# Two-layer transformer: ALiBi multi-query attention, then rotary grouped-query attention and SwiGLU

A Trainium2 kernel in raw Bass, and a series of changes to it. Each change is traced through the code, then its result is given.

The kernel runs two transformer layers on four batches of 256 tokens, with X and the accumulator `acc` held in SBUF as eight row tiles. Most fp32 matrix products are made from a high and a low F32R part by `split_product`; Pool or ScalarE writes the high part, Pool or the Vector subtracts it to get the low part, and the PE multiplies them into eight PSUM banks. Layer 1 walks eight head groups by four batches in `over_groups`, and in the last group it already normalises and turns batches 0 and 1 for the SwiGLU, which then walks `FT` = 11 weight tiles through two slots `raw[n]` and `w[n]`. Every engine has its own program, and only semaphore counts order one engine against another. SBUF is reused between the phases, so the SwiGLU weight loads wait for `room`, the last query projection of the attention.

## The inputs

The reference program's inputs, by name, type and shape:

~~~text
L0_attn_hidden_states: float32 [4, 256, 512]
L0_attn_Wq: float32 [512, 512]
L0_attn_Wkv: float32 [512, 32]
L0_attn_Wo: float32 [512, 512]
L0_ffn_W: float32 [512, 512]
L0_ffn_bias: float32 [512]
L0_ffn_A: float32 [16, 16, 512]
L0_ffn_Bf: float32 [16, 512, 16]
L0_ffn_coeffs: float32 [16]
L0_ffn_scales: float32 [16]
L1_attn_Wq: float32 [4096, 512]
L1_attn_Wk: float32 [1024, 512]
L1_attn_Wv: float32 [1024, 512]
L1_attn_Wo: float32 [512, 4096]
L1_ffn_W_gate: float32 [1376, 512]
L1_ffn_W_up: float32 [1376, 512]
L1_ffn_W_down: float32 [512, 1376]
~~~

## The kernel

This version passes the check below. Parts that the changes do not touch are left out, as marked.

~~~python
from contextlib import ExitStack
import numpy as np
import concourse.bass as bass
from concourse import mybir
F32 = mybir.dt.float32
F32R = mybir.dt.float32r
F16 = mybir.dt.float16
BF16 = mybir.dt.bfloat16
ALU = mybir.AluOpType
ACT = mybir.ActivationFunctionType
P = 128
NB, TB = 4, 256
BT = TB // P
NT = NB * BT
D = 512
KD = D // P
EPS = 1e-5
MASKED = -1e32
H0, HD0 = 32, 16
HPT = P // HD0
SC0 = HD0 ** -0.5
SLOTS = 4
PROB_SCALE = 2.0 ** 15
NEXP, RANK = 16, 16
ER = NEXP * RANK // P
NG, HG, HD1 = 8, 4, 128
SC1 = HD1 ** -0.5
QW = HG * HD1
GW = QW + 2 * HD1
F = 1376
FT = (F + P - 1) // P
SW = P + 2 * P
def alibi_slopes(n):
    start = 2.0 ** (-2.0 ** (-(np.log2(n) - 3)))
    return np.array([start ** (i + 1) for i in range(n)], dtype=np.float32)
def rope_tables():
    theta, factor, high, low, orig = 500000.0, 8.0, 4.0, 1.0, 1024
# ... lines 38 to 45 left out
    cos, sin = np.cos(freqs), np.sin(freqs)
    return (np.concatenate([cos, cos]).astype(np.float32),
            np.concatenate([-sin, sin]).astype(np.float32))
def constants():
    q, c = np.arange(P)[:, None], np.arange(2 * P)[None, :]
    hidden = np.where(c - P > q, np.float32(MASKED), np.float32(0))
    cos, sin = rope_tables()
    return {
        "ident": np.eye(P, dtype=np.float32),
        "causal": hidden.astype(np.float32),
# ... lines 56 to 59 left out
def stand_apart(engine):
    engine.nop(nofuse=True)
class Norm:
# ... lines 63 to 72 left out
    def moments(self, dve, b, source, apart=False):
# ... lines 74 to 82 left out
        dve.tensor_scalar(self.var_eps[:, :], self.mv[:, :, 1], EPS, None, ALU.add)\
           .then_inc(self.var_ready, 1)
    def inverse(self, pool, b, minus_half):
        pool.wait_ge(self.var_ready, b + 1)
        pool.tensor_tensor(self.rstd[:, :], self.var_eps[:, :], minus_half, ALU.pow)\
            .then_inc(self.rstd_ready, 1)
    def apply(self, dve, b, source, target):
# ... lines 90 to 93 left out
def split_product(pe, out, left, right, first, last):
    (lh, ll), (rh, rl) = left, right
    pe.matmul(out, lh, rh, start=first, stop=False)
    pe.matmul(out, lh, rl, start=False, stop=False)
    return pe.matmul(out, ll, rh, start=False, stop=last)
def layer0(nc, dram, X, ps, consts):
    ident, minus_half, consts_in = consts["ident"], consts["minus_half"], consts["in"]
    ctx = ExitStack()
    sb = lambda name, shape, dt: ctx.enter_context(nc.sbuf_tensor(name, shape, dt))
    sem = lambda name: nc.semaphore(name).__enter__()
# ... lines 104 to 109 left out
    def weight(name, shape):
        hi = sb(f"{name}_hi", shape, F32R)
        with nc.sbuf_tensor(f"{name}_raw", shape, F32) as raw:
            pass
        return raw, (hi, sb(f"{name}_lo", shape, F32R))
    wq_raw, wq = weight("wq0", [P, KD, D])
    wo_raw, wo = weight("wo0", [P, KD, D])
# ... lines 117 to 158 left out
    LAG_T, LAG_HI, LAG_LO, LAG_V = 2, 3, 4, 5
    QG = H0 // 4
    AT = {"out": LAG_V, "oT": 6, "oT_out": 7, "wo": 8, "n2": 12, "x1": 13, "n3": 14, "a3": 15, "x1T": 16,
          "x1T_out": 17, "ffn": 20, "n4": 24, "x2": 26,
          "n1": 8, "a1": 10, "xT": 14, "xT_out": 15, "kv": 18, "kv_out": 19, "v": 20, "q0": 24, "q0_out": 26, "q1": 26, "q1_out": 28,
          "qT": (29, 30, 31, 0), "qT_out": (30, 31, 0, 1)}
    CHUNKS = 4
    MERGE = (6, 8, 10, 12)
    def q_bank(t):
        return ps[6 + t][:, :].rearrange("p (h a d) -> p h a d", h=H0, a=1).to_broadcast([P, H0, 2, HD0])
    def turned(bank):
        return ps[bank][:, :].rearrange("p (k n) -> p k n", k=KD)
    def xrow(b, t):
        return X[:, b * BT + t, :]
    def sync(sp):
        tiled = lambda name: dram[name].rearrange("(k p) n -> p k n", p=P)
        for b in range(NB):
# ... lines 176 to 189 left out
    def split_in_place(pl, raw, parts, hi_done, lo_done):
        pl.tensor_scalar(parts[0][:, :, :], raw[:, :, :], 1.0, 1.0, ALU.mult, ALU.mult).then_inc(hi_done, 1)
        pl.wait_ge(hi_done, 1)
        pl.tensor_tensor(parts[1][:, :, :], raw[:, :, :], parts[0][:, :, :].bitcast(F32), ALU.subtract)\
          .then_inc(lo_done, 1)
    def pool(pl):
        pl.wait_ge(small_in, 64)
        ln1.inverse(pl, 0, minus_half[:, 0:BT])
        for h in range(H0):
            pl.tensor_scalar(alibi[:, h, :], distance[:, :], float(slopes[h]) / SC0, 1.0, ALU.mult, ALU.mult)\
              .then_inc(alibi_done, 1)
        split_v(pl, 0)
        copy_v(pl, 0)
        ln1.inverse(pl, 1, minus_half[:, 0:BT])
        pl.wait_ge(wo_in, 16)
        split_in_place(pl, wo_raw, wo, wo_hi, wo_lo)
        pl.wait_ge(w_eff_done, KD)
        split_in_place(pl, wf_raw, wf, wf_hi, wf_lo)
        split_v(pl, 1)
        with pl.Fori(1, NB - 1) as b:
            pool_batch(pl, b, True)
        pool_batch(pl, NB - 1, False)
        for norm in (ln2, ln3, ln4):
            norm.inverse(pl, NB - 1, minus_half[:, 0:BT])
# ... lines 214 to 260 left out
    def act_xT(act, b):
        for t in range(BT):
            act.wait_ge(xT_done, b * BT + t + 1)
            act.activation(xT[0][:, :, t * P:(t + 1) * P], turned(6 + t), ACT.Copy).then_inc(xT_hi, 1)
    def act_kv(act, b):
        act.wait_ge(kv_done, b + 1)
        act.activation(vT[:, :], ps[6][0:HD0, TB:2 * TB], ACT.Copy).then_inc(vT_out, 1)
        act.activation(k_rows[0][:, :], ps[6][:, 0:TB], ACT.Copy).then_inc(k_hi, 1)
    def act_q(act, b, t):
        act.wait_ge(q_done, b * BT + t + 1)
        act.activation(q_slots[:, t, :, 0:2, :], q_bank(t), ACT.Copy).then_inc(q_hi, 1)
# ... lines 272 to 278 left out
    def act_turned(act, b, done, hi):
        for t in range(BT):
            act.wait_ge(done, b * BT + t + 1)
            act.activation(fT[0][:, :, t * P:(t + 1) * P], turned(6 + t), ACT.Copy).then_inc(hi, 1)
# ... lines 283 to 319 left out
    def lo_part(dve, hi, lo, source, ready, count, done):
        dve.wait_ge(ready, count)
        dve.tensor_tensor(lo, source, hi.bitcast(F32), ALU.subtract).then_inc(done, 1)
    def lo_in_place(dve, raw, parts, hi_done, lo_done):
        lo_part(dve, parts[0][:, :, :], parts[1][:, :, :], raw[:, :, :], hi_done, 1, lo_done)
    def vector(dve):
        dve.wait_ge(x_in[0], 16)
        ln1.moments(dve, 0, lambda t: xrow(0, t))
# ... lines 328 to 361 left out
    def dve_n1(dve, b):
        ln1.moments(dve, b, lambda t: xrow(b, t), True)
    def dve_a1(dve, b):
        dve.wait_ge(xT_done, b * BT)
        ln1.apply(dve, b, lambda t: xrow(b, t), lambda t: x_tok[:, t, :])
# ... lines 367 to 391 left out
    def dve_q(dve, b, t):
        lo_part(dve, q_slots[:, t, :, 0:2, :], q_slots[:, t, :, 2:4, :], q_bank(t), q_hi, b * BT + t + 1, q_lo)
# ... lines 394 to 406 left out
    def dve_mask(dve, b, step):
        h = step
        g = b * H0 + h
        dve.wait_ge(s_done, g + 1)
        if not past(b, 1):
            dve.wait_ge(alibi_done, h + 1)
        if past(g, 4):
            dve.wait_ge(pT_done, g - 3)
        stand_apart(dve)
        for qb, (c0, c1) in enumerate(((0, P), (P, SW))):
            dve.tensor_tensor_reduce(prob[:, h % 4, c0:c1], ps[h % 2][:, c0:c1], alibi[:, h, 2 * P - (c1 - c0):2 * P],
                                     -SC0, 3e38, ALU.add, ALU.min, neg_max[:, h % 4, qb:qb + 1]).then_inc(masked, 1)
# ... lines 419 to 431 left out
    def dve_fT(dve, b, hi, lo):
        for t in range(BT):
            lo_part(dve, fT[0][:, :, t * P:(t + 1) * P], fT[1][:, :, t * P:(t + 1) * P], turned(6 + t), hi, b * BT + t + 1, lo)
# ... lines 435 to 438 left out
    def dve_n2(dve, b):
        dve.wait_ge(wo_done, b * BT + BT)
        ln2.moments(dve, b, lambda t: ps[6 + t][:, :], True)
    def dve_x1(dve, b):
        ln2.apply(dve, b, lambda t: ps[6 + t][:, :], lambda t: delta[:, t, :])
        add_delta(dve, b, ln2, x1_done)
    def dve_n3(dve, b):
        dve.wait_ge(x1_done, b * BT + BT)
        ln3.moments(dve, b, lambda t: xrow(b, t), True)
    def dve_a3(dve, b):
        dve.wait_ge(oT_done, b * BT + BT)
        ln3.apply(dve, b, lambda t: xrow(b, t), lambda t: tok[:, t, :])
# ... lines 451 to 456 left out
    def dve_x2(dve, b):
        ln4.apply(dve, b, lambda t: delta[:, t, :], lambda t: delta[:, t, :])
        add_delta(dve, b, ln4, x2_done)
    def dve_merge(dve, k):
        dve.wait_ge(adapters_done, k + 1)
        dve.tensor_tensor(wf_raw[:, k, :], ps[6 + k % 2][:, :], wf_raw[:, k, :], ALU.add).then_inc(w_eff_done, 1)
    def dve_batch(dve, b, tail, prologue):
        for step in range(H0):
# ... lines 465 to 507 left out
            if prologue and step == AT["q1_out"]:
                dve_q(dve, b + 1, 1)
    def tensor(pe):
        pe.wait_ge(consts_in, 16)
        pe_xT(pe, 0)
# ... lines 513 to 664 left out
    def pe_batch(pe, b, tail, prologue):
        for step in range(H0):
# ... lines 667 to 678 left out
            if prologue and step == AT["kv"]:
                pe_kv(pe, b + 1)
            if tail and 0 <= step - AT["ffn"] < CHUNKS:
                pe.wait_ge(wf_lo, 1)
                if prologue:
                    pe.wait_ge(k_lo, b + 2)
                    pe.wait_ge(vT_out, b + 2)
                pe_linear(pe, b - 1, wf, x1T_lo, ffn_done, step - AT["ffn"])
            for t in range(BT):
                if prologue and 0 <= step - AT[f"q{t}"] < 2:
# ... lines 689 to 692 left out
    ctx.close()
    return {"sync": sync, "pool": pool, "scalar": scalar, "vector": vector,
            "tensor": tensor, "done": x2_done, "done_count": NT}
def past(count, n):
    return not isinstance(count, int) or count >= n
def past_end(b):
    return isinstance(b, int) and b == NB
def under_way(b, step, lag):
    return past(b * H0 + step - lag, 0) and not (past_end(b) and step >= lag)
class BatchNorm:
    def __init__(self, name, sb, sem):
# ... lines 704 to 712 left out
    def moments(self, dve, use, source):
# ... lines 714 to 722 left out
        dve.tensor_scalar(self.var_eps[:, n, :], self.mv[:, n, :, 1], EPS, None, ALU.add).then_inc(self.var_ready, 1)
    def inverse(self, pool, use, minus_half):
        pool.wait_ge(self.var_ready, use + 1)
        pool.tensor_tensor(self.rstd[:, use % 2, :], self.var_eps[:, use % 2, :], minus_half[:, 0:BT], ALU.pow)\
            .then_inc(self.rstd_ready, 1)
    def apply(self, dve, use, source, target):
# ... lines 729 to 733 left out
class Stream:
# ... lines 735 to 743 left out
    def rows(self, what, b):
        return lambda t: what[:, b * BT + t, :]
    def post_moments(self, dve, rnd, b):
        self.post.moments(dve, rnd * NB + b, self.rows(self.acc, b))
    def post_apply(self, dve, rnd, b):
        self.post.apply(dve, rnd * NB + b, self.rows(self.acc, b), self.rows(self.acc, b))
    def add(self, engine, rnd, b):
        X, acc = self.X, self.acc
        for t in range(BT):
            n = b * BT + t
            engine.wait_ge(self.post.normed, rnd * NT + n + 1)
            engine.tensor_tensor(X[:, n, :], X[:, n, :], acc[:, n, :], ALU.add).then_inc(self.summed, 1)
    def pre_moments(self, dve, rnd, b):
        if rnd:
            dve.wait_ge(self.summed, b * BT + BT)
        self.pre.moments(dve, rnd * NB + b, self.rows(self.X, b))
    def pre_apply(self, dve, rnd, b):
        self.pre.apply(dve, rnd * NB + b, self.rows(self.X, b), lambda t: self.tok[:, b % 2 * BT + t, :])
# ... lines 762 to 767 left out
    def turned_tile(self, bank):
        return self.ps[bank][:, :].rearrange("p (k n) -> p k n", k=KD)
    def hi(self, act, rnd, n, bank):
        act.wait_ge(self.turned, rnd * NT + n + 1)
        act.activation(self.XT[0][:, :, n * P:(n + 1) * P], self.turned_tile(bank), ACT.Copy).then_inc(self.hi_out, 1)
# ... lines 773 to 776 left out
def layer1_attention(nc, dram, stream, XT, acc, ps, consts, room):
    ident = consts["ident"]
    ctx = ExitStack()
    sb = lambda name, shape, dt: ctx.enter_context(nc.sbuf_tensor(name, shape, dt))
    sem = lambda name: nc.semaphore(name).__enter__()
# ... lines 782 to 808 left out
    BS, BP, BO, BM = (0, 1), (2, 3), 4, (5, 6, 7)
    KC, VC, QC = 0, HD1, 2 * HD1
    half = HD1 // 2
    def heads(bank):
        return ps[bank][:, :].rearrange("p (h n) -> p h n", h=2)
    def over_pair(table):
        return table[:, :].rearrange("p (a n) -> p a n", a=1).to_broadcast([P, 2, TB])
    def over_groups(engine, step):
        for b in range(NB):
            step(0, b, b > 0, True)
        with engine.Fori(1, NG - 1) as g:
            for b in range(NB):
                step(g, b, True, True)
        for b in range(NB):
            step(NG - 1, b, True, b < NB - 1)
    def sync(sp):
        sp.wait_ge(*room)
        sp.dma_start(cos[:, :], dram["cos"]).then_inc(tables_in, 16)
# ... lines 827 to 902 left out
    U = NG * NB
    def finishing(g, b):
        return b - 2 if isinstance(g, int) and g == NG - 1 and b >= 2 else None
    def tensor(pe):
        pe.wait_ge(stream.lo_out, NT)
        pe.wait_ge(kvw_lo, 1)
# ... lines 909 to 913 left out
        def step(g, b, before, after):
            u, nb, pb = g * NB + b, (b + 1) % NB, (b - 1) % NB
            scores(pe, u, b, 0)
            scores(pe, u, b, 1)
            if before:
                prob_v(pe, u - 1, pb, 1)
            if after:
                if nb == 0:
                    pe.wait_ge(kvw_lo, g + 2)
                project_kv(pe, u + 1, nb)
            scores(pe, u, b, 2)
            scores(pe, u, b, 3)
            if after:
                if nb == 0:
                    pe.wait_ge(qw_lo, g + 2)
                project_q(pe, u + 1, nb, 0)
            turn_prob(pe, u, b, 0)
            turn_prob(pe, u, b, 1)
            if after:
                project_q(pe, u + 1, nb, 1)
                turn_v(pe, u + 1, nb)
            if before:
                wait_q_left(pe, u, after, 0)
                if pb == 0:
                    pe.wait_ge(wo_lo, g + 1)
                project_out(pe, u - 1, pb, 0)
            turn_prob(pe, u, b, 2)
            turn_prob(pe, u, b, 3)
            if before:
                wait_q_left(pe, u, after, 1)
                project_out(pe, u - 1, pb, 1)
            done = finishing(g, b)
            if done is not None:
                stream.turn(pe, 1, done * BT, BM[0])
            prob_v(pe, u, b, 0)
            if done is not None:
                pe.wait_ge(stream.lo_out, NT + done * BT + 1)
                stream.turn(pe, 1, done * BT + 1, BM[0])
# ... lines 952 to 956 left out
    def wait_q_left(pe, u, after, t):
        pe.wait_ge(q_cos, u * 2 + 3 + t if after else u * 2 + 1 + t)
# ... lines 959 to 969 left out
    def swap_halves(act, target, source, done):
        act.activation(target[0:half], source[half:HD1], ACT.Copy).then_inc(done, 1)
        act.activation(target[half:HD1], source[0:half], ACT.Copy).then_inc(done, 1)
# ... lines 973 to 979 left out
    def act_k_hi(act, u, b):
        act.wait_ge(k_added, u + 1)
        act.activation(k[b % 2][0][:, :], k_sum[:, :], ACT.Copy).then_inc(k_hi, 1)
# ... lines 983 to 987 left out
    def act_q_hi(act, u, b, p):
        act.wait_ge(q_added, u * 2 + p + 1)
        act.activation(q[b % 2][0][:, 2 * p:2 * p + 2, :], q_sum[:, :, :], ACT.Copy).then_inc(q_hi, 1)
    def act_v_hi(act, u, b):
        act.wait_ge(v_turned, u + 1)
        act.activation(v[b % 2][0][:, :, :], ps[BM[0]][:, 0:TB].rearrange("p (t n) -> p t n", t=BT), ACT.Copy).then_inc(v_hi, 1)
# ... lines 994 to 1000 left out
    def act_pT(act, u, b, h):
        act.wait_ge(pT_done, u * HG + h + 1)
        act.activation(pT[0][:, h, :], ps[BP[h % 2]][:, 0:SW], ACT.Copy).then_inc(pT_hi, 1)
    def act_o(act, u, b, p):
        act.wait_ge(pv_done, u * 2 + p + 1)
        act.activation(oT[0][:, 2 * p:2 * p + 2, :], heads(BO), ACT.Copy).then_inc(o_hi, 1)
# ... lines 1007 to 1016 left out
        def step(g, b, before, after):
            u, nb, pb = g * NB + b, (b + 1) % NB, (b - 1) % NB
            act_exp(act, u, b, 0)
            act_exp(act, u, b, 1)
            if before:
                act_o(act, u - 1, pb, 1)
            if b == 1 and past(g, 1):
                act_wo(act, g)
            if after:
                act_kv(act, u + 1, nb)
            act_exp(act, u, b, 2)
            act_exp(act, u, b, 3)
            if after:
                act_k_hi(act, u + 1, nb)
                act_q(act, u + 1, nb, 0)
            act_pT(act, u, b, 0)
            act_pT(act, u, b, 1)
            if after:
                act_q_hi(act, u + 1, nb, 0)
                act_q(act, u + 1, nb, 1)
                act_q_hi(act, u + 1, nb, 1)
                act_v_hi(act, u + 1, nb)
            act_pT(act, u, b, 2)
            act_pT(act, u, b, 3)
            done = finishing(g, b)
            if done is not None:
                stream.hi(act, 1, done * BT, BM[0])
            act_o(act, u, b, 0)
            if done is not None:
                stream.hi(act, 1, done * BT + 1, BM[0])
            if b == 2 and not (isinstance(g, int) and g == NG - 1):
                act_weights(act, g + 1)
        over_groups(act, step)
        act_o(act, U - 1, NB - 1, 1)
    def dve_kvw(dve, g):
        dve.wait_ge(kvw_hi, g + 1)
        dve.tensor_tensor(w[1][:, :, 0:QC], w_raw[:, :, 0:QC], w[0][:, :, 0:QC].bitcast(F32), ALU.subtract).then_inc(kvw_lo, 1)
# ... lines 1054 to 1062 left out
    def dve_k_lo(dve, u, b):
        dve.wait_ge(k_hi, u + 1)
        dve.tensor_tensor(k[b % 2][1][:, :], k_sum[:, :], k[b % 2][0][:, :].bitcast(F32), ALU.subtract).then_inc(k_lo, 1)
    def dve_q_cos(dve, u, b, p):
        dve.wait_ge(q_halves, u * 4 + 2 * p + 2)
        if (p or past(u, 1)):
            dve.wait_ge(q_lo, u * 2 + p)
        dve.tensor_tensor(q_sum[:, :, :], heads(BM[1 + p]), over_pair(cos), ALU.mult).then_inc(q_cos, 1)
    def dve_q_add(dve, u, b, p):
        dve.wait_ge(q_sin, u * 2 + p + 1)
        dve.wait_ge(q_cos, u * 2 + p + 1)
        dve.tensor_tensor(q_sum[:, :, :], q_sum[:, :, :], q_rot[:, :, :], ALU.add).then_inc(q_added, 1)
    def dve_q_lo(dve, u, b, p):
        dve.wait_ge(q_hi, u * 2 + p + 1)
        dve.tensor_tensor(q[b % 2][1][:, 2 * p:2 * p + 2, :], q_sum[:, :, :],
                          q[b % 2][0][:, 2 * p:2 * p + 2, :].bitcast(F32), ALU.subtract).then_inc(q_lo, 1)
    def dve_v_lo(dve, u, b):
        dve.wait_ge(v_hi, u + 1)
        dve.tensor_tensor(v[b % 2][1][:, :, :], ps[BM[0]][:, 0:TB].rearrange("p (t n) -> p t n", t=BT),
                          v[b % 2][0][:, :, :].bitcast(F32), ALU.subtract).then_inc(v_lo, 1)
    def dve_mask(dve, u, b, h):
        dve.wait_ge(s_done, u * HG + h + 1)
        if past(u, 1):
            dve.wait_ge(pT_done, (u - 1) * HG + h + 1)
        stand_apart(dve)
        for qb, (c0, c1) in enumerate(((0, P), (P, SW))):
            dve.tensor_tensor_reduce(prob[:, h, c0:c1], ps[BS[h % 2]][:, c0:c1], causal[:, 2 * P - (c1 - c0):2 * P],
                                     -SC1, 3e38, ALU.add, ALU.min, neg_max[:, h, qb:qb + 1]).then_inc(masked, 1)
    def dve_inverse(dve, u, b, p):
        dve.wait_ge(exp_done, u * 8 + 4 * p + 4)
        if past(u, 1):
            dve.wait_ge(normed, (u - 1) * 8 + 4 * p + 4)
        stand_apart(dve)
        dve.reciprocal(row_inv[:, 2 * p:2 * p + 2, :], row_sum[:, 2 * p:2 * p + 2, :]).then_inc(inv_done, 1)
    def dve_pT(dve, u, b, h):
        dve.wait_ge(pT_hi, u * HG + h + 1)
        dve.tensor_tensor(pT[1][:, h, :], ps[BP[h % 2]][:, 0:SW], pT[0][:, h, :].bitcast(F32), ALU.subtract).then_inc(pT_lo, 1)
    def dve_o(dve, u, b, p):
        dve.wait_ge(o_hi, u * 2 + p + 1)
        dve.tensor_tensor(oT[1][:, 2 * p:2 * p + 2, :], heads(BO), oT[0][:, 2 * p:2 * p + 2, :].bitcast(F32),
                          ALU.subtract).then_inc(o_lo, 1)
    def dve_add(dve, u, b, t):
        dve.wait_ge(wo_done, u * 2 + t + 1)
        row = acc[:, b * BT + t, :]
        dve.tensor_tensor(row, row, ps[BM[1 + t]][:, :], ALU.add).then_inc(added, 1)
    def finish_moments(dve, b):
        dve.wait_ge(added, ((NG - 1) * NB + b + 1) * 2)
        stream.post_moments(dve, 0, b)
    def vector(dve):
        dve.wait_ge(tables_in, 48)
        dve.wait_ge(acc_zero, 1)
        dve_kvw(dve, 0)
        dve_k_cos(dve, 0, 0)
        dve_k_add(dve, 0, 0)
        dve_k_lo(dve, 0, 0)
        for p in range(2):
            dve_q_cos(dve, 0, 0, p)
            dve_q_add(dve, 0, 0, p)
            dve_q_lo(dve, 0, 0, p)
        dve_v_lo(dve, 0, 0)
        def step(g, b, before, after):
            u, nb, pb = g * NB + b, (b + 1) % NB, (b - 1) % NB
            done = finishing(g, b)
            if done is not None:
                finish_moments(dve, done)
            dve_mask(dve, u, b, 0)
            dve_mask(dve, u, b, 1)
            if done is not None:
                stream.post_apply(dve, 0, done)
                stream.add(dve, 0, done)
            if before:
                dve_o(dve, u - 1, pb, 1)
            if after:
                dve_k_cos(dve, u + 1, nb)
            dve_inverse(dve, u, b, 0)
            dve_mask(dve, u, b, 2)
            dve_mask(dve, u, b, 3)
            if after:
                dve_k_add(dve, u + 1, nb)
                dve_k_lo(dve, u + 1, nb)
            dve_inverse(dve, u, b, 1)
            if done is not None:
                stream.pre_moments(dve, 1, done)
            if after:
                dve_q_cos(dve, u + 1, nb, 0)
            dve_pT(dve, u, b, 0)
            dve_pT(dve, u, b, 1)
            if after:
                dve_q_add(dve, u + 1, nb, 0)
                dve_q_lo(dve, u + 1, nb, 0)
                dve_q_cos(dve, u + 1, nb, 1)
                dve_q_add(dve, u + 1, nb, 1)
            if before:
                dve_add(dve, u - 1, pb, 0)
            if after:
                dve_q_lo(dve, u + 1, nb, 1)
                dve_v_lo(dve, u + 1, nb)
            if done is not None:
                stream.pre_apply(dve, 1, done)
            dve_pT(dve, u, b, 2)
            dve_pT(dve, u, b, 3)
            if before:
                dve_add(dve, u - 1, pb, 1)
            if done is not None:
                stream.lo(dve, 1, done * BT, BM[0])
            dve_o(dve, u, b, 0)
            if done is not None:
                stream.lo(dve, 1, done * BT + 1, BM[0])
            if b == 2 and not (isinstance(g, int) and g == NG - 1):
                dve_kvw(dve, g + 1)
        over_groups(dve, step)
        b = NB - 2
        finish_moments(dve, b)
        dve_o(dve, U - 1, NB - 1, 1)
        stream.post_apply(dve, 0, b)
        stream.add(dve, 0, b)
        dve_add(dve, U - 1, NB - 1, 0)
        stream.pre_moments(dve, 1, b)
        dve_add(dve, U - 1, NB - 1, 1)
        finish_moments(dve, b + 1)
        stream.pre_apply(dve, 1, b)
        stream.post_apply(dve, 0, b + 1)
        stream.add(dve, 0, b + 1)
        stream.pre_moments(dve, 1, b + 1)
        stream.pre_apply(dve, 1, b + 1)
    def pool_qw(pl, g):
        pl.wait_ge(qw_hi, g + 1)
        pl.tensor_tensor(w[1][:, :, QC:GW], w_raw[:, :, QC:GW], w[0][:, :, QC:GW].bitcast(F32), ALU.subtract).then_inc(qw_lo, 1)
    def pool_wo(pl, g):
        pl.wait_ge(wo_hi, g + 1)
        pl.tensor_tensor(wo[1][:, :, :], wo_raw[:, :, :], wo[0][:, :, :].bitcast(F32), ALU.subtract).then_inc(wo_lo, 1)
    def pool_k(pl, u, b):
        pl.wait_ge(k_halves, u * 2 + 2)
        pl.tensor_tensor(k_rot[:, :], k_rot[:, :], sin[:, :], ALU.mult).then_inc(k_sin, 1)
    def pool_q(pl, u, b, p):
        pl.wait_ge(q_halves, u * 4 + 2 * p + 2)
        pl.tensor_tensor(q_rot[:, :, :], q_rot[:, :, :], over_pair(sin), ALU.mult).then_inc(q_sin, 1)
    def pool_norm(pl, u, b, p):
        pl.wait_ge(inv_done, u * 2 + p + 1)
        stand_apart(pl)
        for h in (2 * p, 2 * p + 1):
            for qb, (c0, c1) in enumerate(((0, P), (P, SW))):
                pl.tensor_scalar(prob[:, h, c0:c1], prob[:, h, c0:c1], row_inv[:, h, qb:qb + 1], 1.0, ALU.mult, ALU.mult)\
                  .then_inc(normed, 1)
    def pool(pl, next_weights):
        pl.memset(acc[:, :, :], 0.0).then_inc(acc_zero, 1)
        pl.wait_ge(tables_in, 48)
        pool_qw(pl, 0)
        pool_k(pl, 0, 0)
        pool_q(pl, 0, 0, 0)
        pool_q(pl, 0, 0, 1)
        pool_wo(pl, 0)
        def step(g, b, before, after):
            u, nb, pb = g * NB + b, (b + 1) % NB, (b - 1) % NB
            if b == 1 and past(g, 1):
                pool_wo(pl, g)
            done = finishing(g, b)
            if done is not None:
                stream.post.inverse(pl, done, stream.minus_half)
            if after:
                pool_k(pl, u + 1, nb)
            pool_norm(pl, u, b, 0)
            if after:
                pool_q(pl, u + 1, nb, 0)
            pool_norm(pl, u, b, 1)
            if done is not None:
                stream.pre.inverse(pl, NB + done, stream.minus_half)
            if after:
                pool_q(pl, u + 1, nb, 1)
            if b == 2 and not (isinstance(g, int) and g == NG - 1):
                pool_qw(pl, g + 1)
        over_groups(pl, step)
        next_weights(pl)
        for b in (NB - 2, NB - 1):
            stream.post.inverse(pl, b, stream.minus_half)
            stream.pre.inverse(pl, NB + b, stream.minus_half)
    ctx.close()
    return {"sync": sync, "pool": pool, "scalar": scalar, "vector": vector, "tensor": tensor,
            "weights_over": (q_done, U * 2)}
def swiglu(nc, dram, stream, XT, acc, ps, room):
    ctx = ExitStack()
    sb = lambda name, shape, dt: ctx.enter_context(nc.sbuf_tensor(name, shape, dt))
    sem = lambda name: nc.semaphore(name).__enter__()
    GU, W = KD * 2 * P, KD * 2 * P + D
    C = 2
    TC = NT // C * P
    raw = [sb(f"ffn_raw{n}", [P, W], F32) for n in range(2)]
    w = [[sb(f"ffn_w{n}_{x}", [P, W], F32R) for x in ("hi", "lo")] for n in range(2)]
    act_gate = sb("act_gate", [P, C, TC], F32)
    h32 = sb("h32", [P, C, TC], F32)
    h = [[sb(f"h{n}_{x}", [P, C, TC], F32R) for x in ("hi", "lo")] for n in range(2)]
    raw_in = [sem(f"ffn_raw_in{n}") for n in range(2)]
    gu_hi, gu_lo, dw_hi, dw_lo = (sem(n) for n in ("gu_hi", "gu_lo", "dw_hi", "dw_lo"))
    gate_done, up_done, gate_out, h_done, h_hi, h_lo = (sem("ffn_" + n) for n in ("gate_done", "up_done", "gate_out", "h_done", "h_hi", "h_lo"))
    down_done, down_added = sem("down_done"), sem("down_added")
    def over_tiles(engine, step):
        for f in range(3):
            step(f, f % 2)
        with engine.Fori(1, (FT - 1) // 2) as i:
            step(2 * i + 1, 1)
            step(2 * i + 2, 0)
    def sync(sp):
        sp.wait_ge(*room)
        for f in range(2):
            sp.dma_start(raw[f][:, :], dram["ffn_w"][f]).then_inc(raw_in[f], 16)
        with sp.Fori(1, (FT - 1) // 2) as i:
            for n in range(2):
                sp.wait_ge(dw_lo, 2 * i + n - 1)
                sp.dma_start(raw[n][:, :], dram["ffn_w"][2 * i + n]).then_inc(raw_in[n], 16)
        sp.wait_ge(dw_lo, FT - 2)
        sp.dma_start(raw[(FT - 1) % 2][:, :], dram["ffn_w"][FT - 1]).then_inc(raw_in[(FT - 1) % 2], 16)
    def tensor(pe):
        def step(f, n):
            pe.wait_ge(gu_lo, f + 1)
            for c in range(C):
                if isinstance(f, int) and f == 0:
                    if c == 1:
                        for t in range(NT // C, NT):
                            stream.turn(pe, 1, t, t)
                    pe.wait_ge(stream.lo_out, NT + (c + 1) * (NT // C))
                for up, done in ((0, gate_done), (1, up_done)):
                    if past(f, 1):
                        pe.wait_ge(h_done, (f - 1) * C + c + 1)
                    for k in range(KD):
                        cols = slice(k * 2 * P + up * P, k * 2 * P + up * P + P)
                        xs = slice(c * TC, (c + 1) * TC)
                        last = split_product(pe, ps[2 * c + up][:, :], (w[n][0][:, cols], w[n][1][:, cols]),
                                             (XT[0][:, k, xs], XT[1][:, k, xs]), k == 0, k == KD - 1)
                    last.then_inc(done, 1)
            if past(f, 1):
                down(f - 1, 1 - n)
        def down(f, n):
            pe.wait_ge(dw_lo, f + 1)
            for t in range(NT):
                c, ts = t // (NT // C), slice(t % (NT // C) * P, (t % (NT // C) + 1) * P)
# ... lines 1298 to 1301 left out
                last = split_product(pe, ps[4 + t % 4][:, :], (h[n][0][:, c, ts], h[n][1][:, c, ts]),
                                     (w[n][0][:, GU:W], w[n][1][:, GU:W]), True, True)
                last.then_inc(down_done, 1)
        over_tiles(pe, step)
        down(FT - 1, (FT - 1) % 2)
    def scalar(act):
        def step(f, n):
            for c in range(C):
                act.wait_ge(gate_done, f * C + c + 1)
                if past(f, 1):
                    act.wait_ge(h_done, (f - 1) * C + c + 1)
                act.activation(act_gate[:, c, :], ps[2 * c][:, :], ACT.Silu).then_inc(gate_out, 1)
                if c == 0 and isinstance(f, int) and f == 0:
                    for t in range(NT // C, NT):
                        stream.hi(act, 1, t, t)
            for c in range(C):
                act.wait_ge(h_done, f * C + c + 1)
                act.activation(h[n][0][:, c, :], h32[:, c, :], ACT.Copy).then_inc(h_hi, 1)
        over_tiles(act, step)
    def vector(dve):
        def step(f, n):
            for c in range(C):
                dve.wait_ge(gate_out, f * C + c + 1)
                dve.wait_ge(up_done, f * C + c + 1)
                if past(f, 1):
                    dve.wait_ge(h_lo, (f - 1) * C + c + 1)
                dve.tensor_tensor(h32[:, c, :], ps[2 * c + 1][:, :], act_gate[:, c, :], ALU.mult).then_inc(h_done, 1)
                if c == 0 and isinstance(f, int) and f == 0:
                    for t in range(NT // C, NT):
                        stream.lo(dve, 1, t, t)
            if past(f, 1):
                add(f - 1)
        def add(f):
            for t in range(NT):
                dve.wait_ge(down_done, f * NT + t + 1)
                if past(f, 1):
                    dve.wait_ge(down_added, (f - 1) * NT + t + 1)
                    dve.tensor_tensor(acc[:, t, :], acc[:, t, :], ps[4 + t % 4][:, :], ALU.add).then_inc(down_added, 1)
                else:
                    dve.tensor_copy(acc[:, t, :], ps[4 + t % 4][:, :]).then_inc(down_added, 1)
                if isinstance(f, int) and f == FT - 1 and t % BT == BT - 1:
                    dve.wait_ge(down_added, f * NT + t + 1)
                    b = t // BT
                    stream.post_moments(dve, 1, b)
                    if b:
                        stream.post_apply(dve, 1, b - 1)
            if isinstance(f, int) and f == FT - 1:
                stream.post_apply(dve, 1, NB - 1)
        over_tiles(dve, step)
        add(FT - 1)
    def split(pl, f, n, cols, hi, lo, used, count):
        if past(f, 2):
            pl.wait_ge(used, (f - 1) * count)
        stand_apart(pl)
        pl.tensor_scalar(w[n][0][:, cols], raw[n][:, cols], 1.0, 1.0, ALU.mult, ALU.mult).then_inc(hi, 1)
        pl.wait_ge(hi, f + 1)
        pl.tensor_tensor(w[n][1][:, cols], raw[n][:, cols], w[n][0][:, cols].bitcast(F32), ALU.subtract).then_inc(lo, 1)
    def split_gate_up(pl, f, n):
        pl.wait_ge(raw_in[n], (f - n) * 8 + 16)
        split(pl, f, n, slice(0, GU), gu_hi, gu_lo, up_done, C)
    def split_down(pl, f, n):
        split(pl, f, n, slice(GU, W), dw_hi, dw_lo, down_done, NT)
    def first_weights(pl):
        split_gate_up(pl, 0, 0)
    def pool(pl):
        def step(f, n, ahead=True):
            for c in range(C):
                pl.wait_ge(h_hi, f * C + c + 1)
                pl.tensor_tensor(h[n][1][:, c, :], h32[:, c, :], h[n][0][:, c, :].bitcast(F32), ALU.subtract).then_inc(h_lo, 1)
            if ahead:
                split_down(pl, f + 1, 1 - n)
                split_gate_up(pl, f + 2, n)
        split_down(pl, 0, 0)
        split_gate_up(pl, 1, 1)
        for f in range(2):
            step(f, f)
        with pl.Fori(1, (FT - 3) // 2) as i:
            step(2 * i, 0)
            step(2 * i + 1, 1)
        step(FT - 3, (FT - 3) % 2)
        step(FT - 2, (FT - 2) % 2, False)
        split_down(pl, FT - 1, (FT - 1) % 2)
        step(FT - 1, (FT - 1) % 2, False)
        for b in range(NB + 1):
            if b < NB:
                stream.post.inverse(pl, NB + b, stream.minus_half)
            if b:
                stream.add(pl, 1, b - 1)
    ctx.close()
    return {"sync": sync, "first_weights": first_weights, "pool": pool, "scalar": scalar, "vector": vector,
            "tensor": tensor}
def host_layout(inp):
    c = np.ascontiguousarray
    wkv = np.asarray(inp["L0_attn_Wkv"])
    wk, wv = wkv[:, :HD0], wkv[:, HD0:]
    a = {
        "x": c(np.asarray(inp["L0_attn_hidden_states"]).reshape(NB * TB, D)),
        "wq0": c(inp["L0_attn_Wq"]),
        "wkv0": c(np.concatenate([np.tile(wk, (1, HPT)), wv], 1).reshape(KD, P, P + HD0).transpose(1, 0, 2)),
        "wo0": c(inp["L0_attn_Wo"]),
        "wf0": c(np.asarray(inp["L0_ffn_W"]).T),
        "bias0": c(inp["L0_ffn_bias"]),
        "a0": c(np.asarray(inp["L0_ffn_A"]).reshape(NEXP * RANK, D)),
        "bf0": c(np.asarray(inp["L0_ffn_Bf"]).transpose(0, 2, 1).reshape(NEXP * RANK, D)),
        "gate_w": c(np.stack([np.repeat(np.asarray(inp[n]), RANK).reshape(ER, P).T
                              for n in ("L0_ffn_coeffs", "L0_ffn_scales")], 1)),
    }
    columns = np.concatenate([np.asarray(inp["L1_attn_W" + n]).reshape(NG, -1, D) for n in "kvq"], 1)
    a["w1"] = c(columns.reshape(NG, GW, KD, P).transpose(0, 3, 2, 1))
    a["wo1"] = c(np.asarray(inp["L1_attn_Wo"]).T.reshape(NG, HG, P, D).transpose(0, 2, 1, 3))
    pad = ((0, FT * P - F), (0, 0))
    gate, up = (np.pad(np.asarray(inp["L1_ffn_W_" + n]), pad).reshape(FT, P, KD, P).transpose(0, 3, 2, 1)
                for n in ("gate", "up"))
    down = np.pad(np.asarray(inp["L1_ffn_W_down"]).T, pad).reshape(FT, P, D)
    a["ffn_w"] = c(np.concatenate([np.concatenate([gate, up], 3).reshape(FT, P, KD * 2 * P), down], 2))
    return a
def build(nc, dram, out):
    with ExitStack() as ctx:
        sb = lambda name, shape, dt: ctx.enter_context(nc.sbuf_tensor(name, shape, dt))
        sem = lambda name: nc.semaphore(name).__enter__()
        X = sb("X", [P, NT, D], F32)
        ident = sb("ident_sb", [P, P], F32)
        minus_half = sb("minus_half", [P, NT], F32)
        ps = [ctx.enter_context(nc.psum_tensor(f"bank{i}", [P, 512], F32)) for i in range(8)]
        ident_in, half_set, out_done = (sem(n) for n in ("ident_in", "half_set", "out_done"))
        consts = {"ident": ident, "minus_half": minus_half, "in": ident_in}
        l0 = layer0(nc, dram, X, ps, consts)
        l0_over = (l0["done"], l0["done_count"])
        XT = [sb(f"XT_{x}", [P, KD, NB * TB], F32R) for x in ("hi", "lo")]
        acc = sb("acc", [P, NT, D], F32)
        stream = Stream(sb, sem, X, XT, acc, ps, ident, minus_half)
        attention = layer1_attention(nc, dram, stream, XT, acc, ps, consts, l0_over)
        ffn = swiglu(nc, dram, stream, XT, acc, ps, attention["weights_over"])
        block = ctx.enter_context(nc.Block())
        @block.sync
        def _(sp):
            sp.dma_start(ident[:, :], dram["ident"]).then_inc(ident_in, 16)
            l0["sync"](sp)
            attention["sync"](sp)
            ffn["sync"](sp)
            rows = out.rearrange("(n p) d -> p n d", p=P)
            for t in range(NT):
                sp.wait_ge(stream.summed, NT + t + 1)
                sp.dma_start(rows[:, t, :], X[:, t, :]).then_inc(out_done, 16)
            sp.wait_ge(out_done, NT * 16)
        @block.gpsimd
        def _(pl):
            pl.memset(minus_half[:, :], -0.5).then_inc(half_set, 1)
            pl.wait_ge(half_set, 1)
            l0["pool"](pl)
            pl.wait_ge(*l0_over)
            for b in range(NB):
                stream.pre.inverse(pl, b, minus_half)
            attention["pool"](pl, ffn["first_weights"])
            ffn["pool"](pl)
        @block.scalar
        def _(act):
            l0["scalar"](act)
            for t in range(NT):
                stream.hi(act, 0, t, t)
            attention["scalar"](act)
            ffn["scalar"](act)
        @block.vector
        def _(dve):
            l0["vector"](dve)
            dve.wait_ge(*l0_over)
            stream.pre_moments(dve, 0, 0)
            for b in range(NB + 1):
                if b + 1 < NB:
                    stream.pre_moments(dve, 0, b + 1)
                if b < NB:
                    stream.pre_apply(dve, 0, b)
                if b:
                    for t in range((b - 1) * BT, b * BT):
                        stream.lo(dve, 0, t, t)
            attention["vector"](dve)
            ffn["vector"](dve)
        @block.tensor
        def _(pe):
            l0["tensor"](pe)
            for t in range(NT):
                stream.turn(pe, 0, t, t)
            attention["tensor"](pe)
            ffn["tensor"](pe)
def kernel(**inputs):
    import concourse.bacc as bacc
    from concourse.bass_utils import run_bass_kernel_spmd
    nc = bacc.Bacc("TRN2", target_bir_lowering=False, num_devices=1)
    arrays = {**host_layout(inputs), **constants()}
    dram = {name: nc.dram_tensor(f"in_{name}_dram", a.shape, mybir.dt.from_np(a.dtype), kind="ExternalInput").ap()
            for name, a in arrays.items()}
    out = nc.dram_tensor("out_dram", [NB * TB, D], F32, kind="ExternalOutput").ap()
    build(nc, dram, out)
    result = run_bass_kernel_spmd(nc, [{f"in_{name}_dram": a for name, a in arrays.items()}], core_ids=[0])
    return result.results[0]["out_dram"].reshape(NB, TB, D)
~~~

## The check

Each version is built for the chip and then run in the instruction-level simulator with its race detector on. The run must end, and the outputs must be finite and agree with the reference within bounds. A version can fail by a data race (a PSUM bank conflict among them), a semaphore race, a deadlock, NaN or inf, wrong values, a read of memory that it has not written, or a refusal by the build. The simulator fills memory that was never written with NaN and refuses most reads of bytes that still belong to an earlier tile.

## Change 1, to the kernel above

~~~diff
--- before.py
+++ after.py
@@ -1204,7 +1204,7 @@
             for qb, (c0, c1) in enumerate(((0, P), (P, SW))):
                 pl.tensor_scalar(prob[:, h, c0:c1], prob[:, h, c0:c1], row_inv[:, h, qb:qb + 1], 1.0, ALU.mult, ALU.mult)\
                   .then_inc(normed, 1)
-    def pool(pl, next_weights):
+    def pool(pl):
         pl.memset(acc[:, :, :], 0.0).then_inc(acc_zero, 1)
         pl.wait_ge(tables_in, 48)
         pool_qw(pl, 0)
@@ -1232,7 +1232,6 @@
             if b == 2 and not (isinstance(g, int) and g == NG - 1):
                 pool_qw(pl, g + 1)
         over_groups(pl, step)
-        next_weights(pl)
         for b in (NB - 2, NB - 1):
             stream.post.inverse(pl, b, stream.minus_half)
             stream.pre.inverse(pl, NB + b, stream.minus_half)
@@ -1361,8 +1360,6 @@
         split(pl, f, n, slice(0, GU), gu_hi, gu_lo, up_done, C)
     def split_down(pl, f, n):
         split(pl, f, n, slice(GU, W), dw_hi, dw_lo, down_done, NT)
-    def first_weights(pl):
-        split_gate_up(pl, 0, 0)
     def pool(pl):
         def step(f, n, ahead=True):
             for c in range(C):
@@ -1371,6 +1368,7 @@
             if ahead:
                 split_down(pl, f + 1, 1 - n)
                 split_gate_up(pl, f + 2, n)
+        split_gate_up(pl, 0, 0)
         split_down(pl, 0, 0)
         split_gate_up(pl, 1, 1)
         for f in range(2):
@@ -1388,8 +1386,7 @@
             if b:
                 stream.add(pl, 1, b - 1)
     ctx.close()
-    return {"sync": sync, "first_weights": first_weights, "pool": pool, "scalar": scalar, "vector": vector,
-            "tensor": tensor}
+    return {"sync": sync, "pool": pool, "scalar": scalar, "vector": vector, "tensor": tensor}
 def host_layout(inp):
     c = np.ascontiguousarray
     wkv = np.asarray(inp["L0_attn_Wkv"])
@@ -1452,7 +1449,7 @@
             pl.wait_ge(*l0_over)
             for b in range(NB):
                 stream.pre.inverse(pl, b, minus_half)
-            attention["pool"](pl, ffn["first_weights"])
+            attention["pool"](pl)
             ffn["pool"](pl)
         @block.scalar
         def _(act):
~~~

The change moves the Pool split of the first gate-and-up weights from `first_weights`, called before the last `inverse` calls of the attention, to the start of `pool` in `swiglu`. Two things are to be checked: whether nothing that those `inverse` calls wait for depends on `gu_lo`, and whether `gu_hi` and `gu_lo` still count one increment per tile, in tile order.

The four `inverse` calls wait on `var_ready` for 3 and 7, then 4 and 8, which the Vector raises in `moments`. The Vector gets there through `summed` and `added`; `added` comes from `dve_add`, which waits on `wo_done` from the PE's attention program. The PE first meets `pe.wait_ge(gu_lo, f + 1)` after `attention["tensor"](pe)`. Rows 4 to 7 are turned behind `gu_lo`, but they come after `pre_apply`, and the rows of `tok` that it refills held batches 0 and 1, which `finishing` has turned inside attention. No `inverse` call therefore depends on the moved split.

Each `split` raises its `hi` and `lo` once. Pool calls `split_gate_up` for tiles 0 and 1, steps 0 and 1 add tiles 2 and 3, the loop over `i` = 1, 2, 3 adds 4 to 9, and step 8 adds 10. That is eleven calls for `FT` = 11, in order, so each `wait_ge(hi, f + 1)` answers its own write. The wait for `raw_in[0]` at 16 also still stands ahead of `split_down(pl, 0, 0)`.

Verdict: it passes the check.

Result: the version passed the check.

## Change 2, to the kernel above

~~~diff
--- before.py
+++ after.py
@@ -1172,7 +1172,7 @@
                 dve_kvw(dve, g + 1)
         over_groups(dve, step)
         b = NB - 2
-        finish_moments(dve, b)
+        stream.post_moments(dve, 0, b)
         dve_o(dve, U - 1, NB - 1, 1)
         stream.post_apply(dve, 0, b)
         stream.add(dve, 0, b)
~~~

The change replaces `finish_moments(dve, b)` after `over_groups` with `stream.post_moments(dve, 0, b)`, which leaves out the wait on `added` for batch `NB - 2`. Two things are to be checked: whether both `dve_add` writes to that batch's rows of `acc` are complete before the moments read them, and whether the `stream.lo` and `dve_o` instructions in between order that write and read.

In the last step, `g` = 7 and `b` = 3, `dve_add(dve, u - 1, pb, 0)` and `dve_add(dve, u - 1, pb, 1)` write rows 4 and 5 of `acc`, with `u - 1` = 30 and `pb` = 2. They bring `added` to 61 and 62, and 62 is the count dropped. `stream.post_moments(dve, 0, b)` reads both rows for `b` = 2, so a wait that covers the adds has to stand in between.

`finishing` gives 1 here, so the Vector goes on with `stream.lo` for row 2, `dve_o`, and `stream.lo` for row 3. Eight rows of round 0 and rows 0 and 1 leave `lo_out` at 10; row 2 makes 11. The PE turns row 3 into `BM[0]` only after `pe.wait_ge(stream.lo_out, NT + done * BT + 1)`, which is 11. The second `stream.lo` takes row 3 from `BM[0]`, a read that the race-free kernel orders behind that turn, hence behind the first `stream.lo`. The Trainium skill's PSUM page calls the VectorE queue strict FIFO, so the semaphore of the first `stream.lo` vouches for the two adds queued before it; the adds are covered.

Verdict: it passes the check.

Result: the version passed the check.

## Change 3, on top of change 1

~~~diff
--- before.py
+++ after.py
@@ -1179,7 +1179,7 @@
         dve_add(dve, U - 1, NB - 1, 0)
         stream.pre_moments(dve, 1, b)
         dve_add(dve, U - 1, NB - 1, 1)
-        finish_moments(dve, b + 1)
+        stream.post_moments(dve, 0, b + 1)
         stream.pre_apply(dve, 1, b)
         stream.post_apply(dve, 0, b + 1)
         stream.add(dve, 0, b + 1)
~~~

The change replaces `finish_moments(dve, b + 1)` with `stream.post_moments(dve, 0, b + 1)`, so the last batch's moments start without a wait on `added`. Two things are to be checked: whether the write of `dve_add(dve, U - 1, NB - 1, 1)` to `acc` is complete before the moments read that row, and whether the earlier row's `dve_add` is ordered before its read across `stream.pre_moments`.

`dve_add(dve, U - 1, NB - 1, 1)` writes row 7 of `acc` and raises `added` to 64, the one semaphore it signals. `finish_moments` asked for (7 * 4 + 3 + 1) * 2 = 64. The next line is now `stream.post_moments(dve, 0, b + 1)`, which hands `self.post.moments` the engine, a use number and rows 6 and 7; `added` is local to `layer1_attention` and is not handed over. The Trainium skill's VectorE page states that the DRAIN after an op does not make a same-engine read-after-write safe. The read of row 7 therefore races with the add.

Row 6 is written by `dve_add(dve, U - 1, NB - 1, 0)`, and `stream.pre_moments(dve, 1, b)` follows it. Its wait on `summed` for 6 is answered by an older `stream.add`. Its closing `tensor_scalar`, however, reads `self.mv`, which the Vector fills in the same call, and the race-free kernel orders that read behind its writer. That writer is queued after the first add, so row 6 is covered. Row 7's add comes after all of this and is not.

Verdict: it fails with a data race.

Result: the version failed with a data race.

~~~text
RaceCondition: Single-core race (core 0)
READ(acc) without proper synchronization with prior op WRITE(acc) which is DVE instruction #2111, but this READ is only synchronized with DVE instructions through #2109.
Prior Instruction I-4906 : DVE TensorTensor wait:S[wo_done1]>=64 out=[dt.float32@acc_set+3584:[[4096, 128], [1, 512]]] in=[dt.float32@acc_set+3584:[[4096, 128], [1, 512]], dt.float32@bank7_set:[[512, 128], [1, 512]]] op=AluOpType.add  update:S[added1]++1
Current Instruction I-4909 : DVE BNStats out=[dt.float32@post_six_set+18:[[24, 128], [1, 6]]] in=[dt.float32@acc_set+3584:[[4096, 128], [1, 512]]]  update:S[post_stats_done]++1
~~~

## Change 4, on top of change 1

~~~diff
--- before.py
+++ after.py
@@ -1124,7 +1124,7 @@
             u, nb, pb = g * NB + b, (b + 1) % NB, (b - 1) % NB
             done = finishing(g, b)
             if done is not None:
-                finish_moments(dve, done)
+                stream.post_moments(dve, 0, done)
             dve_mask(dve, u, b, 0)
             dve_mask(dve, u, b, 1)
             if done is not None:
~~~

The change calls `stream.post_moments` directly at the top of the Vector `step` in the last group, without the wait on `added` that `finish_moments` made. Two things are to be checked: whether the previous step's second `dve_add` to `acc` is complete before the moments read that row, and whether the instructions between them, `dve_o` and in one step `stream.lo`, order the two.

At `g` = 7, `b` = 2, `finishing` gives 0, and `stream.post_moments(dve, 0, done)` reads rows 0 and 1 of `acc`. The step before, `u` = 29, wrote them with `dve_add(dve, u - 1, pb, 0)` and `dve_add(dve, u - 1, pb, 1)`, which raise `added` to 57 and 58. The dropped wait asked for 58. `finishing` gave None at `b` = 1, so no `stream.lo` stands in that step.

After the first add, `dve_q_lo` waits on `q_hi` at 62, which `act_q_hi` raises behind `q_added`: that vouches for `dve_q_add`, queued just before the add. `dve_v_lo`, both `dve_pT`, the second add and `dve_o` wait for turned V, turned probabilities, `wo_done` and `o_hi`; their Vector inputs, such as the `pT` parts of heads 0 and 1, are older still, and `acc` feeds none. Neither add is covered, and the row 0 read races first. At `b` = 3, `stream.lo` does order the pair. The Trainium skill's VectorE page measured one intervening DVE op as enough, so a chip might not show the fault; the race detector demands the semaphore.

Verdict: it fails with a data race.

Result: the version failed with a data race.

~~~text
RaceCondition: Single-core race (core 0)
READ(acc) without proper synchronization with prior op WRITE(acc) which is DVE instruction #1990, but this READ is only synchronized with DVE instructions through #1989.
Prior Instruction I-4681 : DVE TensorTensor wait:S[wo_done1]>=57 out=[dt.float32@acc_set:[[4096, 128], [1, 512]]] in=[dt.float32@acc_set:[[4096, 128], [1, 512]], dt.float32@bank6_set:[[512, 128], [1, 512]]] op=AluOpType.add  update:S[added1]++1
Current Instruction I-4694 : DVE BNStats out=[dt.float32@post_six_set:[[24, 128], [1, 6]]] in=[dt.float32@acc_set:[[4096, 128], [1, 512]]]  update:S[post_stats_done]++1
~~~
